# A change to a kernel

A Trainium2 kernel in raw Bass. Each change is traced through the code before it is run; then its result is given, and at the end why.

## The inputs

The reference program's inputs, by name, type and shape:

~~~text
x: float32 [8, 512, 256]
ctx_1024: float32 [8, 1024, 256]
mask_BxSxS2_bk0: bool [8, 512, 1024]
L0_xattn_w_q: float32 [256, 256]
L0_xattn_w_k: float32 [256, 256]
L0_xattn_w_v: float32 [256, 256]
L0_xattn_w_o: float32 [256, 256]
L0_ffn_w_router: float32 [256]
L0_ffn_W_qkv: float32 [768, 256]
L0_ffn_W_out: float32 [256, 256]
L0_ffn_g1: float32 [256]
L0_ffn_g2: float32 [256]
L0_ffn_W1: float32 [682, 256]
L0_ffn_W2: float32 [682, 256]
L0_ffn_W3: float32 [256, 682]
~~~

## The kernel

This version passes the check below. Parts that the changes do not touch are left out, as marked.

~~~python
from contextlib import ExitStack
import concourse.bass as bass
from concourse import mybir
P = 128
B = 8
S = 512
SK = 1024
D = 256
H = 16
HD = D // H
KC = D // P
QT = S // P
KT = SK // P
M2 = 2
H8 = H // M2
G = 4
HG = H // G
NPAIR = 6
K_PART = [0, 0, 0, 1, 1, 2]
Q_PART = [0, 1, 2, 0, 1, 0]
K_RUNS = [(0, 0, 3, 1), (1, 3, 2, 1), (2, 5, 1, 1)]
Q_RUNS = [(0, 0, 2, 3), (0, 5, 1, 1), (1, 1, 2, 3), (2, 2, 1, 1)]
N_RUNS = len(K_RUNS) + len(Q_RUNS)
ROW_MASK = NPAIR * HD
ROW_MAX = ROW_MASK + 1
ROWS = ROW_MAX + 3
CAP = 128
DFF = 682
FT = 6
BIG = 2.0 ** 30
SAFE = 60.0
LN_EPS = 1e-5
RMS_EPS = 1e-6
# ... lines 34 to 37 left out
ALU = mybir.AluOpType
ACT = mybir.ActivationFunctionType
AX = mybir.AxisListType
def take(eng, sem, n=1):
    eng.wait_ge(sem, n)
    eng.sem_inc(sem, -n)
def program(nc, io, out):
    dram = lambda name, shape, dt: nc.dram_tensor(name, shape, dt, kind="Internal").ap()
# ... lines 46 to 49 left out
    with ExitStack() as top:
        sb = lambda name, shape, dt=F32: top.enter_context(nc.sbuf_tensor(name, shape, dt))
        bank = [top.enter_context(nc.psum_tensor(f"bank{i}", [P, 512], F32)) for i in range(4, 8)]
        pair_bank = [top.enter_context(nc.psum_tensor(f"pair_bank{i}", [P, 2, 512], F32)) for i in range(2)]
# ... lines 54 to 61 left out
def project_phase(nc, top, io, ks_dram, qs_dram, v_dram, banks, ident, flags, flags_i, ones3):
    with ExitStack() as ctx:
        sb = lambda name, shape, dt=F32: ctx.enter_context(nc.sbuf_tensor(name, shape, dt))
        sem = lambda name: top.enter_context(nc.semaphore(name))
# ... lines 66 to 116 left out
        USE = {"k00": 0, "k01": 1, "k10": 2, "k11": 3, "v0": 4, "v1": 5, "v2": 6, "v3": 7,
# ... lines 118 to 121 left out
        def part(i, kind, m, half, j):
            return parts_q[i][m][:, j, :] if kind == "q" else parts_k[i][m][:, j, half * 512:(half + 1) * 512]
# ... lines 124 to 126 left out
            def weights(w, src, s):
                sp.dma_start(w[:], src.rearrange("(c p) n -> p c n", p=P)).then_inc(s, 16)
            def load(b, i):
                take(sp, ctx_free)
                sp.dma_start(ctx_sb[i][:], io["ctxT"][b].rearrange("(c p) k -> p c k", p=P)).then_inc(ctx_in[i], 16)
                take(sp, x_free)
                sp.dma_start(x_sb[i][:], io["x"][b].rearrange("(t p) d -> p t d", p=P)).then_inc(x_in[i], 16)
                take(sp, mask_free)
                sp.dma_start(mask_u8[i][:], io["mask"][b].rearrange("(t p) k -> p t k", p=P)).then_inc(mask_in[i], 16)
            def store_parts(b, i, m, parts, dst, runs):
                blocks = dst[b, m, 0:ROW_MASK].rearrange("(r d) h k -> (d h) r k", d=HD)
                for j, r0, n, step in runs:
                    src = parts[:, j, :].unsqueeze(1)
                    sp.dma_start(blocks[:, r0:r0 + (n - 1) * step + 1:step, :],
                                 src.broadcast_to([P, n, src.shape[2]])).then_inc(parts_stored[i], 16)
# ... lines 142 to 203 left out
                    def head_part(n):
                        kind, m, half = qk_tiles[n]
                        take(act, qk_ready)
                        nc.scalar.activation(part(i, kind, m, half, 0), tile_bank(kind, m, half), ACT.Copy
                                             ).then_inc(head_part_ready, 1)
                    def middle_part(n):
                        kind, m, half = qk_tiles[n]
                        take(act, rest_ready)
                        nc.scalar.activation(part(i, kind, m, half, 1), rest[n % 3][:], ACT.Copy).then_inc(mid_ready, 1)
                    def mask_sum(t):
                        nc.scalar.activation(mask_bf[:, t], mask_u8[i][:, t], ACT.Copy, accum_out=masked[:, t:t + 1])
# ... lines 215 to 227 left out
                    def v_tiles(n):
                        take(act, v_ready)
                        nc.scalar.activation(v_sb[:, 2 * n:2 * n + 2, :], banks[USE[f"v{n}"]], ACT.Copy
                                             ).then_inc(bank_free[USE[f"v{n}"]], 1)
# ... lines 232 to 273 left out
                    def rest_and_max(n):
                        kind, m, half = qk_tiles[n]
                        take(dve, head_part_ready)
                        take(dve, rest_used)
                        nc.vector.tensor_tensor(rest[n % 3][:], tile_bank(kind, m, half), part(i, kind, m, half, 0),
                                                ALU.subtract).then_inc(rest_ready, 1)
                        nc.vector.tensor_reduce(absmax[:, n:n + 1], tile_bank(kind, m, half), op=ALU.max, axis=AX.X,
                                                apply_absolute_value=True).then_inc(tile_free(kind, m, half), 1)
# ... lines 282 to 335 left out
            def use_bank(name):
                take(pe, bank_free[USE[name]])
                return banks[USE[name]]
            with pe.Fori(0, B // 2) as bb:
                for i in range(2):
                    def project(kind, m, half):
                        w, src = (wq, xnT) if kind == "q" else (wk, ctx_sb[i])
                        dst = use_bank(f"q{m}" if kind == "q" else f"k{m}{half}")
                        for kc in range(KC):
                            last = nc.tensor.matmul(dst, w[:, kc, m * P:(m + 1) * P],
                                                    src[:, kc, half * 512:(half + 1) * 512],
                                                    start=(kc == 0), stop=(kc == KC - 1))
                            if kind == "q" and m == 0 and kc == 0:
                                last.then_inc(maskbf_free, 1)
                        last.then_inc(qk_ready, 1)
# ... lines 351 to 391 left out
def maximum_phase(nc, top, io, ks_dram, qs_dram, mask_dram, pair_bank, bank, ident, flags_i):
    with ExitStack() as ctx:
        sb = lambda name, shape, dt=F32: ctx.enter_context(nc.sbuf_tensor(name, shape, dt))
        sem = lambda name: top.enter_context(nc.semaphore(name))
# ... lines 396 to 491 left out
def main_phase(nc, top, io, out, ks_dram, qs_dram, v_dram, mask_dram, pair_bank, bank, ident, flags_i, ones3):
    o_bank, misc = bank[0:2], bank[2:4]
    with ExitStack() as ctx:
        sb = lambda name, shape, dt=F32: ctx.enter_context(nc.sbuf_tensor(name, shape, dt))
        sem = lambda name: top.enter_context(nc.semaphore(name))
# ... lines 497 to 509 left out
        wout = sb("wout", [P, G, D])
        w1, w2 = (sb(n, [P, KC, FT * P]) for n in ("w1", "w2"))
        w3 = sb("w3", [P, FT, D])
        wr_b, g1_b, g2_b = (sb(n, [P, D]) for n in ("wr_b", "g1_b", "g2_b"))
        iota_r = sb("iota_r", [P, CAP])
        before = sb("before", [P, QT, S], BF16)
# ... lines 516 to 574 left out
        N_W = 1 + 1 + 4 + 1 + 1 + 2 + 3
        @block.sync
        def _(sp):
            general = sp.value_load(flags_i[0:1, 0:1], min_val=0, max_val=1)
            def load_group(b, g):
                m, h0 = g // (G // M2), (g % (G // M2)) * HG
                take(sp, group_free)
                sp.dma_start(ks[0:ROW_MAX, g], ks_dram[b, m, 0:ROW_MAX, h0:h0 + HG, :]).then_inc(group_in[g], 16)
                sp.dma_start(qs[0:ROWS, g], qs_dram[b, m, :, h0:h0 + HG, :]).then_inc(group_in[g], 16)
                take(sp, v_in_free)
                src = v_dram[b].rearrange("(t p) n -> p t n", p=P)[:, :, g * HG * HD:(g + 1) * HG * HD]
                sp.dma_start(v_in_sb[g % 2][:], src).then_inc(v_in[g % 2], 16)
            def compact(g):
                if g == 0:
                    take(sp, ot_free)
                take(sp, opad_ready)
                r0 = (g % 2) * HG * HD
                for j in range(HG):
                    sp.dma_start(o_t[r0 + HD * j:r0 + HD * (j + 1), g // 2], o_pad[32 * j:32 * j + HD, g]
                                 ).then_inc(ot_ready, 16)
            def load_mask(b):
                with sp.If(general == 1):
                    take(sp, maskfix_free)
                    sp.dma_start(mask_fix[:], mask_dram[b].rearrange("(t p) k -> p t k", p=P)).then_inc(maskfix_in, 16)
            def load_x(b):
                take(sp, xres_free)
                sp.dma_start(x1[:], io["x"][b].rearrange("(t p) d -> p t d", p=P)).then_inc(xres_in, 16)
            def store(b):
                take(sp, out_ready)
                sp.dma_start(out[b].rearrange("(t p) d -> p t d", p=P), out_sb[:]).then_inc(out_stored, 16)
# ... lines 605 to 612 left out
            for j in range(HG):
                sp.dma_start(wout[32 * j:32 * j + HD], wout_rows[j]).then_inc(w_in, 16)
            sp.dma_start(w1[:, :, 0:DFF], io["w1T"].rearrange("(c p) n -> p c n", p=P)).then_inc(w_in, 16)
            sp.dma_start(w2[:, :, 0:DFF], io["w2T"].rearrange("(c p) n -> p c n", p=P)).then_inc(w_in, 16)
            full = DFF // P
# ... lines 618 to 650 left out
        def _(pool):
            def spread_v(g):
                take(pool, v_in[g % 2], 16)
                take(pool, va_free)
                nc.gpsimd.tensor_copy(va[:, :, g, :, 0:HD], v_in_sb[g % 2][:].rearrange("p t (h d) -> p t h d", h=HG)
                                      ).then_inc(va_ready, 1)
                pool.drain().then_inc(v_in_free, 1)
            nc.gpsimd.memset(va[:].rearrange("p t g h c -> p (t g h) c")[:, :, HD:32], 1.0)
            nc.gpsimd.memset(v_s[:, :, HD:32], 1.0)
            nc.gpsimd.memset(wout[:], 0.0)
            nc.gpsimd.memset(w1[:, :, DFF:], 0.0)
            nc.gpsimd.memset(w2[:, :, DFF:], 0.0)
            nc.gpsimd.memset(w3[:, DFF // P], 0.0)
# ... lines 664 to 684 left out
            def rms(col):
                take(pool, ms_ready)
                nc.gpsimd.tensor_scalar(ms[:, col + 1:col + 2], ms[:, col:col + 1], 1.0 / D, RMS_EPS, ALU.mult, ALU.add)
                pool.drain()
                nc.gpsimd.tensor_tensor(ms[:, col:col + 1], ms[:, col + 1:col + 2], neg_half[:, 0:1], ALU.pow
                                        ).then_inc(rms_ready, 1)
            def norm():
                take(pool, var2_ready)
                nc.gpsimd.tensor_scalar(veps[:], mv[:, :, 1], LN_EPS, None, ALU.add)
                pool.drain()
                nc.gpsimd.tensor_tensor(rstd[:], veps[:], neg_half[:], ALU.pow).then_inc(rstd2_ready, 1)
            def make_base():
                take(pool, y_ready)
                take(pool, base_free)
                nc.gpsimd.tensor_tensor(base[:], x1[:], y[:], ALU.add).then_inc(base_ready, 1)
                pool.drain().then_inc(xres_free, 1)
            def batch(first, last):
                norm()
                spread_v(3)
                rms(0)
                if not first:
                    rms(2)
                if not last:
                    spread_v(0)
                    spread_v(1)
                make_base()
                if not last:
                    spread_v(2)
# ... lines 713 to 723 left out
        def act_step(act, s):
            for pr in range(2):
                take(act, s_ready[pr])
                nc.scalar.activation(probs[s % 2][:, 2 * pr:2 * pr + 2, :], pair_bank[pr][:], ACT.Exp,
                                     scale=HD ** -0.5).then_inc(s_read[pr], 1)
        def act_ffn(act, stage):
            if stage == "selT":
                take(act, selT_ready)
                nc.scalar.activation(sel_t[:], misc[1][:], ACT.Copy).then_inc(misc_free[1], 1)
                act.drain().then_inc(selT_sb, 1)
            elif stage == "spread":
                take(act, spread_ready)
                nc.scalar.activation(all_scores[:], misc[1][:], ACT.Copy).then_inc(misc_free[1], 1)
                act.drain().then_inc(all_ready, 1)
            elif stage == "hid2T":
                take(act, hid2T_ready)
                nc.scalar.activation(hid_t[:], misc[1][:, 0:KC * CAP].rearrange("p (c k) -> p c k", c=KC), ACT.Copy
                                     ).then_inc(misc_free[1], 1)
                act.drain().then_inc(hid2T_sb, 1)
            elif stage == "hidT":
                take(act, hidT_ready)
                nc.scalar.activation(hid_t[:], misc[1][:, 0:KC * CAP].rearrange("p (c k) -> p c k", c=KC), ACT.Copy
                                     ).then_inc(misc_free[1], 1)
                act.drain().then_inc(hidT_sb, 1)
            elif stage == "qv":
                take(act, qv_ready)
                nc.scalar.activation(q_t[:], misc[1][:, 0:KC * CAP].rearrange("p (c k) -> p c k", c=KC), ACT.Copy)
                nc.scalar.activation(v_s[:, :, 0:HD], misc[1][:, D:2 * D].rearrange("p (h d) -> p h d", h=H), ACT.Copy).then_inc(misc_free[1], 1)
                act.drain().then_inc(qv_sb, 1)
            elif stage == "exp":
                take(act, scm_ready)
                nc.scalar.activation(sc[:], sc[:], ACT.Exp, scale=HD ** -0.5).then_inc(p_ready, 1)
            elif stage.startswith("pT"):
# ... lines 757 to 760 left out
                if n == 3:
                    act.drain().then_inc(pT_sb, 1)
            elif stage in ("u0", "u1"):
                r = int(stage[1])
                take(act, u_ready)
                take(act, sig_used)
                nc.scalar.activation(sig[r][:], misc[0][:, 0:3 * P], ACT.Exp, scale=-1.0)
                nc.scalar.activation(up[r][:], misc[0][:, 0:3 * P], ACT.Copy).then_inc(misc_free[0], 1)
            elif stage in ("w0", "w1"):
                r = int(stage[1])
                take(act, w_ready)
# ... lines 772 to 775 left out
        def _(act):
            def batch(parts):
                for s in range(G * KT):
                    act_step(act, s)
                    for part, stage, at in ACT_SLOT:
                        if at == s and part in parts:
                            act_ffn(act, stage)
            batch("")
            batch("A")
            with act.Fori(2, B) as b:
                batch("AB")
            for stage in ACT_END:
                act_ffn(act, stage)
        def normalised(dve, dst, src, free):
            nc.vector.tensor_copy(o_sb[:], src[:]).then_inc(free, 1)
            dve.drain()
            nc.vector.transpose(den[:], o_sb[:])
            dve.drain()
            nc.vector.reciprocal(inv[:], den[:].rearrange("p (c r) -> p c r", r=32)[:, :, HD])
            dve.drain()
            nc.vector.tensor_copy(den[:].rearrange("p (c r) -> p c r", r=32), inv[:].unsqueeze(2).broadcast_to([P, S // 32, 32]))
            dve.drain()
            nc.vector.transpose(den_rows[:], den[:])
            dve.drain()
            return nc.vector.tensor_tensor(dst, o_sb[:], den_rows[:], ALU.mult)
        def group_end(dve, g):
            dve.drain()
            take(dve, o_ready)
            dve.sem_inc(group_free, 1)
            dve.sem_inc(va_free, 1)
            normalised(dve, o_pad[:, g], o_bank[g % 2], o_free).then_inc(opad_ready, 1)
        def square_sum(dve, src, col):
            nc.vector.scalar_tensor_tensor(out=prod, in0=src, scalar=1.0, in1=src, op0=ALU.mult, op1=ALU.mult,
                                           accum_out=ms[:, col:col + 1])
            dve.drain().then_inc(ms_ready, 1)
# ... lines 811 to 937 left out
            def batch(parts):
                for part, stage in DVE_ORDER:
                    if part == "group":
                        group_end(dve, stage)
                    elif part in parts:
                        dve_ffn(dve, stage)
            batch("")
            take(dve, consts)
            batch("A")
            with dve.Fori(2, B) as b:
                batch("AB")
            for stage in DVE_END:
                dve_ffn(dve, stage)
        def scores(pe, s, general, first):
            g, t = s // KT, s % KT
            if t == 0:
                take(pe, group_in[g], 32)
            if general and s == 0:
                if not first:
                    take(pe, s_read[0])
                    take(pe, s_read[1])
                    pe.sem_inc(maskfix_free, 1)
                take(pe, maskfix_in, 16)
            for pr in range(2):
                if s > 0 or (not first and not general):
                    take(pe, s_read[pr])
                for e in range(2):
                    j = 2 * pr + e
                    last = nc.tensor.matmul(pair_bank[pr][:, e], ks[0:ROWS, g, j, t * P:(t + 1) * P],
                                            qs[0:ROWS, g, j, :], start=True, stop=not general)
                    if general:
                        for n in range(QT):
                            last = nc.tensor.matmul(pair_bank[pr][:, e, n * P:(n + 1) * P],
                                                    mask_fix[:, n, t * P:(t + 1) * P], lower[:],
                                                    start=False, stop=(n == QT - 1))
                last.then_inc(s_ready[pr], 1)
        def values(pe, s):
            g, t = s // KT, s % KT
            if t == 0:
                take(pe, va_ready)
                take(pe, o_free)
            for j in range(HG):
                last = nc.tensor.matmul(o_bank[g % 2][32 * j:32 * j + 32], va[:, t, g, j], probs[s % 2][:, j],
                                        start=(t == 0), stop=(t == KT - 1))
            if t == KT - 1:
                last.then_inc(o_ready, 1)
        def pe_attention(pe, parts, general, first=False):
            for s in range(G * KT):
                scores(pe, s, general, first)
                if s > 0 or not first:
                    values(pe, (s - 1) % (G * KT))
                for part, stage, at in PE_SLOT:
                    if at == s and part in parts:
                        pe_ffn(pe, stage)
        def transposes(dst, srcs):
            for n, src in enumerate(srcs):
                last = nc.tensor.transpose(dst[:, n * P:(n + 1) * P], src, ident[:])
            return last
        def product(dst, pairs):
            for n, (a, c) in enumerate(pairs):
                last = nc.tensor.matmul(dst, a, c, start=(n == 0), stop=(n == len(pairs) - 1))
            return last
        def pe_ffn(pe, stage):
            if stage in ("wo0", "wo1", "wo2", "wo3"):
                t = int(stage[2])
                pr, e = t // 2, t % 2
                if t == 0:
                    take(pe, ot_ready, 16 * G * HG)
                if e == 0:
                    take(pe, misc_free[pr])
                last = product(misc[pr][:, e * D:(e + 1) * D], [(o_t[:, c, t * P:(t + 1) * P], wo[:, c]) for c in range(KC)])
                if e == 1:
                    last.then_inc(wo_ready, 1)
            elif stage == "spread":
                take(pe, score_ready)
                take(pe, misc_free[1])
                transposes(misc[1], [score[:, t:t + 1].broadcast_to([P, P]) for t in range(QT)]).then_inc(spread_ready, 1)
            elif stage == "gather":
                take(pe, sel_ready)
                take(pe, misc_free[1])
                product(misc[1][:, 0:D], [(sel[:, t], y[:, t]) for t in range(QT)]).then_inc(gather_ready, 1)
            elif stage == "selT":
                take(pe, misc_free[1])
                transposes(misc[1], [sel[:, t] for t in range(QT)]).then_inc(selT_ready, 1)
            elif stage == "hid2T":
                take(pe, hid2_ready)
                take(pe, misc_free[1])
                transposes(misc[1], [x_keep[:, c * P:(c + 1) * P] for c in range(KC)]).then_inc(hid2T_ready, 1)
            elif stage == "hidT":
                take(pe, hid_ready)
                take(pe, misc_free[1])
                transposes(misc[1], [hid[:, c * P:(c + 1) * P] for c in range(KC)]).then_inc(hidT_ready, 1)
            elif stage == "q":
                take(pe, hidT_sb)
                take(pe, misc_free[1])
                for n in range(2):
                    product(misc[1][:, n * CAP:(n + 1) * CAP],
                            [(wqkv[:, c, n * P:(n + 1) * P], hid_t[:, c]) for c in range(KC)])
            elif stage == "v":
                product(misc[1][:, D:2 * D], [(hid_t[:, c], wqkv[:, c, 2 * D:3 * D]) for c in range(KC)]
                        ).then_inc(qv_ready, 1)
            elif stage in ("k0", "k1"):
                n = int(stage[1])
                if n == 0:
                    take(pe, misc_free[0])
                last = product(misc[0][:, n * CAP:(n + 1) * CAP],
                               [(wqkv[:, c, D + n * P:D + (n + 1) * P], hid_t[:, c]) for c in range(KC)])
                if n == 1:
                    last.then_inc(k_ready, 1)
            elif stage in ("sc0", "sc1"):
                m = int(stage[2])
                if m == 0:
                    take(pe, kb_ready)
                    take(pe, qv_sb)
                for e in range(2):
                    take(pe, misc_free[e])
                    nc.tensor.matmul(misc[e][:], q_t[:, m], k_block[:, m, 4 * e:4 * e + 4, :], start=True, stop=True
                                     ).then_inc(sc_ready, 1)
            elif stage in ("pT0", "pT1"):
                m = int(stage[2])
                if m == 0:
                    take(pe, p_ready)
                for e in range(2):
                    take(pe, misc_free[e])
                    h0 = 8 * m + 4 * e
                    transposes(misc[e], [sc[:, h] for h in range(h0, h0 + 4)]).then_inc(pT_ready, 1)
            elif stage in ("pv0", "pv1"):
                r = int(stage[2])
                if r == 0:
                    take(pe, pT_sb)
                    take(pe, misc_free[0])
                for g in range(2 * r, 2 * r + 2):
                    for j in range(HG):
                        last = nc.tensor.matmul(misc[0][32 * j:32 * j + 32, g * CAP:(g + 1) * CAP], v_s[:, HG * g + j],
                                                p_t[:, HG * g + j], start=True, stop=True)
                if r == 1:
                    last.then_inc(pv_ready, 1)
            elif stage.startswith("wout"):
                g = int(stage[4])
                if g == 0:
                    take(pe, os_ready)
                    take(pe, misc_free[0])
                last = nc.tensor.matmul(misc[0][:, 0:D], os_t[:, g], wout[:, g], start=(g == 0), stop=(g == G - 1))
                if g == G - 1:
                    last.then_inc(att_ready, 1)
            elif stage in ("u0", "u1", "w0", "w1a", "w1b"):
                r = int(stage[1])
                if stage == "u0":
                    take(pe, hid2T_sb)
                w, i, ready = (w1, 0, u_ready) if stage[0] == "u" else (w2, 1, w_ready)
                tiles = {"w1a": (0, 1), "w1b": (2,)}.get(stage, (0, 1, 2))
                if 0 in tiles:
                    take(pe, misc_free[i])
                for f in tiles:
                    last = product(misc[i][:, f * P:(f + 1) * P],
                                   [(w[:, c, (3 * r + f) * P:(3 * r + f + 1) * P], hid_t[:, c]) for c in range(KC)])
                if 2 in tiles:
                    last.then_inc(ready, 1)
            elif stage in ("down0", "down1"):
                r = int(stage[4])
                take(pe, gate_ready)
                if r == 0:
                    take(pe, misc_free[0])
                for f in range(3 * r, 3 * r + 3):
                    last = nc.tensor.matmul(misc[0][:, 0:D], gate[:, f], w3[:, f], start=(f == 0), stop=(f == FT - 1))
                if r == 1:
                    last.then_inc(ff_ready, 1)
            elif stage in ("scat1", "scat0"):
                pr = int(stage[4])
                if pr == 1:
                    take(pe, delta_ready)
                    take(pe, selT_sb)
                take(pe, misc_free[pr])
                for e in range(2):
                    t = 2 * pr + e
                    last = nc.tensor.matmul(misc[pr][:, e * D:(e + 1) * D], sel_t[:, t * P:(t + 1) * P], att[:],
                                            start=True, stop=True)
                last.then_inc(scat_ready, 1)
        @block.tensor
        def _(pe):
            in_general = pe.value_load(flags_i[0:1, 0:1], min_val=0, max_val=1)
            pe.wait_ge(rows_set, 16)
            take(pe, lower_set)
            def batches(general):
                pe_attention(pe, "", general, first=True)
                pe.wait_ge(w_in, 16 * N_W)
                pe_attention(pe, "A", general)
                with pe.Fori(2, B) as b:
                    pe_attention(pe, "AB", general)
                take(pe, s_read[0])
                take(pe, s_read[1])
                values(pe, G * KT - 1)
            with pe.If(in_general == 1):
                batches(True)
            with pe.Else():
                batches(False)
            for stage in PE_END:
                pe_ffn(pe, stage)
PE_SLOT = [("B", "pv0", 1), ("B", "pv1", 1), ("B", "selT", 2), ("A", "wo0", 3), ("A", "wo1", 4), ("A", "wo2", 5),
           ("A", "wo3", 6), ("B", "wout0", 7), ("B", "wout1", 8), ("A", "spread", 9), ("B", "wout2", 10),
           ("B", "wout3", 11), ("A", "gather", 13), ("A", "hidT", 15), ("A", "q", 16), ("A", "v", 17), ("A", "k0", 18), ("A", "k1", 18),
           ("B", "hid2T", 18), ("B", "u0", 19), ("B", "w0", 20), ("B", "u1", 21), ("B", "w1a", 22), ("B", "w1b", 23),
           ("A", "sc0", 24), ("A", "sc1", 25), ("B", "down0", 26), ("B", "down1", 27),
           ("B", "scat1", 28), ("B", "scat0", 29), ("A", "pT0", 30), ("A", "pT1", 31)]
ACT_SLOT = [("B", "selT", 2), ("A", "spread", 9), ("A", "hidT", 15), ("A", "qv", 17),
            ("B", "hid2T", 18), ("B", "u0", 19), ("B", "w0", 20), ("B", "u1", 21), ("B", "w1", 23), ("A", "exp", 28),
            ("A", "pT0", 30), ("A", "pT1", 30), ("A", "pT2", 31), ("A", "pT3", 31)]
DVE_ORDER = [("B", "base"), ("B", "os"), ("A", "x1"), ("A", "y"), ("A", "rank"), ("A", "hid"), ("group", 0),
             ("B", "hid2"), ("A", "k_block"), ("group", 1), ("B", "gate0"), ("B", "gate1"), ("A", "softmax"),
             ("B", "delta"), ("group", 2), ("B", "out"), ("A", "keep"), ("group", 3)]
PE_END = ["pv0", "pv1", "selT", "wo0", "wo1", "wo2", "wo3", "wout0", "wout1", "spread", "wout2", "wout3", "gather",
          "hidT", "q", "v", "k0", "k1", "hid2T", "sc0", "sc1", "u0", "w0", "u1", "w1a", "w1b", "pT0", "pT1", "pv0", "pv1",
          "down0", "down1", "scat1", "scat0", "wout0", "wout1", "wout2", "wout3", "selT", "hid2T",
          "u0", "w0", "u1", "w1a", "w1b", "down0", "down1", "scat1", "scat0"]
ACT_END = ["selT", "spread", "hidT", "qv", "hid2T", "u0", "w0", "u1", "w1", "exp", "pT0", "pT1", "pT2", "pT3",
           "selT", "hid2T", "u0", "w0", "u1", "w1"]
DVE_END = ["base", "os", "x1", "y", "rank", "hid", "hid2", "k_block", "softmax", "gate0", "gate1", "keep", "os",
           "delta", "out", "hid2", "base", "gate0", "gate1", "delta", "out"]
def kernel(**inputs):
    import numpy as np
    import concourse.bacc as bacc
    from concourse import mybir
    from concourse.bass_utils import run_bass_kernel_spmd
    c = np.ascontiguousarray
    a = {k: np.asarray(v) for k, v in inputs.items()}
    def head_minor(w):
        return c(w.reshape(M2, H8, HD, D).transpose(0, 2, 1, 3).reshape(D, D).T)
    arrays = {
        "x": c(a["x"]),
        "ctxT": c(a["ctx_1024"].transpose(0, 2, 1)),
        "mask": c(a["mask_BxSxS2_bk0"]),
        "wqT": head_minor(a["L0_xattn_w_q"]),
        "wkT": head_minor(a["L0_xattn_w_k"]),
        "wvT": c(a["L0_xattn_w_v"].T),
        "woT": c(a["L0_xattn_w_o"].T),
        "w_router": c(a["L0_ffn_w_router"]),
        "wqkvT": c(a["L0_ffn_W_qkv"].T),
        "woutT": c(a["L0_ffn_W_out"].T),
        "g1": c(a["L0_ffn_g1"]),
        "g2": c(a["L0_ffn_g2"]),
        "w1T": c(a["L0_ffn_W1"].T),
        "w2T": c(a["L0_ffn_W2"].T),
        "w3T": c(a["L0_ffn_W3"].T),
    }
    nc = bacc.Bacc("TRN2", target_bir_lowering=False, num_devices=1)
    io = {n: nc.dram_tensor(f"in_{n}", v.shape, mybir.dt.from_np(v.dtype), kind="ExternalInput").ap()
          for n, v in arrays.items()}
    out = nc.dram_tensor("out_dram", (B, S, D), mybir.dt.float32, kind="ExternalOutput").ap()
    program(nc, io, out)
    r = run_bass_kernel_spmd(nc, [{f"in_{n}": v for n, v in arrays.items()}], core_ids=[0])
    return r.results[0]["out_dram"]
~~~

## The check

Each version is built for the chip and then run in the instruction-level simulator with its race detector on. The run must end, and the outputs must be finite and agree with the reference within bounds. A version can fail by a data race, a semaphore race, a deadlock, NaN or inf, wrong values, a read of memory that it has not written, or a refusal by the build. The simulator fills memory that was never written with NaN and refuses most reads of bytes that still belong to an earlier tile.

## Change 1, to the kernel above

~~~diff
--- before.py
+++ after.py
@@ -1139,9 +1139,9 @@
            ("B", "hid2T", 18), ("B", "u0", 19), ("B", "w0", 20), ("B", "u1", 21), ("B", "w1a", 22), ("B", "w1b", 23),
            ("A", "sc0", 24), ("A", "sc1", 25), ("B", "down0", 26), ("B", "down1", 27),
            ("B", "scat1", 28), ("B", "scat0", 29), ("A", "pT0", 30), ("A", "pT1", 31)]
-ACT_SLOT = [("B", "selT", 2), ("A", "spread", 9), ("A", "hidT", 15), ("A", "qv", 17),
+ACT_SLOT = [("B", "pT3", 0), ("B", "selT", 2), ("A", "spread", 9), ("A", "hidT", 15), ("A", "qv", 17),
             ("B", "hid2T", 18), ("B", "u0", 19), ("B", "w0", 20), ("B", "u1", 21), ("B", "w1", 23), ("A", "exp", 28),
-            ("A", "pT0", 30), ("A", "pT1", 30), ("A", "pT2", 31), ("A", "pT3", 31)]
+            ("A", "pT0", 30), ("A", "pT1", 30), ("A", "pT2", 31)]
 DVE_ORDER = [("B", "base"), ("B", "os"), ("A", "x1"), ("A", "y"), ("A", "rank"), ("A", "hid"), ("group", 0),
              ("B", "hid2"), ("A", "k_block"), ("group", 1), ("B", "gate0"), ("B", "gate1"), ("A", "softmax"),
              ("B", "delta"), ("group", 2), ("B", "out"), ("A", "keep"), ("group", 3)]
~~~

### Trace

1. The diff has one hunk, in the scalar engine's table. `("B", "pT3", 0)` is added at the head of `ACT_SLOT`, and `("A", "pT3", 31)` is removed from its tail. This touches the copy out of `misc[1]` for the fourth transpose group, the `act.drain().then_inc(pT_sb, 1)` that follows it, and whatever `pT_ready`/`misc_free` lines sit in the omitted 757 to 760. `ACT_END`, `PE_SLOT` and `PE_END` are unchanged.

2. First trips on the scalar engine. `batch("")` runs no stage. `batch("A")` runs `pT0` and `pT1` at step 30 and `pT2` at step 31; previously `pT3` followed there. The first trip of `act.Fori(2, B)` runs `batch("AB")`, so after `act_step(act, 0)` it now runs `pT3`, which gives `pT_sb` its first increment.

3. Does the delay block the tensor engine inside the loop? At step 31, `pT1` writes `misc[0]` and then `misc[1]`, after `take(pe, misc_free[e])`. The tensor engine then enters the next trip: `scores(0)` takes `s_read`, given by the scalar engine's step 31, and increments `s_ready`. The scalar engine's step 0 consumes that and then runs `pT3`. Only at slot 1 does the tensor engine meet `pv0`, with `take(pe, pT_sb)`. The scalar engine therefore needs nothing beyond `scores(0)`, and the tensor engine can supply it. No cycle arises here.

4. Is `misc[1]` or the `p_t` data exposed in that window? The next printed tensor write to `misc[1]` is `selT` at slot 2, behind `take(pe, misc_free[1])` and behind `pv0`, which already waited for `pT_sb`. The increment sits on a drain after the copy, and the Trainium skill's PSUM page says a drain waits for the engine to go fully idle, so `p_t` is complete when `pv0` reads it. The exact increment of `misc_free` in the copy is in omitted lines, but the `pT_sb` wait alone orders the copy before `selT`. That window is closed.

5. Middle trip, b = 4: step 0 runs `pT3` for the softmax of trip 3, slot 1 of the tensor engine consumes it, and steps 30 and 31 run `pT0`, `pT1` and `pT2` of trip 4. Each trip makes one increment and one take, so the value returns to 0.

6. Last trip, b = 7: step 0 finishes trip 6's `pT3`; step 31 ends with `pT2`. Trip 7's fourth copy is still owed. Which line performs it? After the loop the scalar engine runs `for stage in ACT_END`, whose list begins `"selT", "spread", "hidT"`. Its only `pT3` is the fourteenth entry, which follows the tail's own `pT0`, `pT1` and `pT2`. No stage before `selT` supplies the owed copy.

7. Count `pT_sb`. Before the change: one increment in `batch("A")`, six in the loop, one in `ACT_END`, eight in all. Takes by `pv0`: six in the loop (slot 1, part B) and two in `PE_END`, eight in all. After the change: zero in `batch("A")`, six in the loop, one in `ACT_END`, seven in all, against eight takes. The printed increment is guarded by `if n == 3`, so `pT2` gives none.

8. Follow the tail. The tensor engine finishes its loop, runs `values(G * KT - 1)`, leaves the If or Else and starts `PE_END` with `pv0`. Six increments have been taken by six loop trips, so `pT_sb` is 0 and it waits. The scalar engine starts `ACT_END` with `selT`: `take(act, selT_ready)`. Six `selT` transposes in the loop were matched by six takes, so `selT_ready` is 0. The seventh comes from the third entry of `PE_END`, after `pv0`. Could the scalar engine get past it? No: `act_ffn` opens the stage with that wait, and the instruction stream is in order. Tensor waits for scalar, and scalar waits for tensor.

9. Both branches of `flags_i` call the same `batches`, so the mask case does not alter the count. The vector engine's tail is partly omitted; its waits cannot add a `pT3` to the scalar stream.

10. Weighing: the loop trips stay ordered, and no earlier race or unwritten read emerges from the printed lines. The missing seventh copy in the tail is certain on every schedule, and the forecast is that the run stops there with the tensor engine at `pT_sb` and the scalar engine at `selT_ready`: a deadlock.

Verdict before the run: it deadlocks (chance of passing: 2 in 100).

### Result

The version deadlocked.

~~~text
DeadlockException: Deadlock detected!
simulate(): machine quiescent with 5 timeline(s) still parked — deadlock:
  Core 0: PE waits for ACT, ACT waits for PE.
  The program has branches, so an instruction said to be still to come may never run.
  Core 0: PE is stuck at I-8512 (EventSemaphore, just before kernel.py:1071): pT_sb (Sem223) is 0 and must be >= 1. ACT I-3199 (Drain, just before kernel.py:732) would add 1, but comes 40 instructions after I-3144, where ACT is stuck.
  Core 0: ACT is stuck at I-3144 (EventSemaphore, just before kernel.py:732): selT_ready (Sem207) is 0 and must be >= 1. PE I-8536 (Matmult, kernel.py:994) would add 1, but comes 22 instructions after I-8512, where PE is stuck; 1 more instruction would add to it.
  Core 0: PL is stuck at I-2451 (EventSemaphore, just before kernel.py:693): var2_ready (Sem197) is 0 and must be >= 1. DVE I-3730 (Drain, just before kernel.py:831) would add 1, but comes 30 instructions after I-3697, where DVE is stuck.
  Core 0: DVE is stuck at I-3697 (EventSemaphore, just before kernel.py:790): pv_ready (Sem224) is 0 and must be >= 1. PE I-8530 (Matmult, kernel.py:1071) would add 1, but comes 17 instructions after I-8512, where PE is stuck; 1 more instruction would add to it.
  Core 0: SP is stuck at I-2257 (EventSemaphore, just before kernel.py:604): out_ready (Sem238) is 0 and must be >= 1. DVE I-3860 (Drain, just after kernel.py:917) would add 1, but comes 142 instructions after I-3697, where DVE is stuck; 1 more instruction would add to it.
~~~

## Trying a fix

Steps 6 to 8 found it: PE at I-8512 on `pT_sb` (Sem223) and ACT at I-3144 on `selT_ready` (Sem207) are the two waits of step 8. The repair must supply the last trip's owed `pT3` ahead of `selT` in `ACT_END`.

~~~diff
--- before.py
+++ after.py
@@ -1150,5 +1150,5 @@
           "down0", "down1", "scat1", "scat0", "wout0", "wout1", "wout2", "wout3", "selT", "hid2T",
           "u0", "w0", "u1", "w1a", "w1b", "down0", "down1", "scat1", "scat0"]
-ACT_END = ["selT", "spread", "hidT", "qv", "hid2T", "u0", "w0", "u1", "w1", "exp", "pT0", "pT1", "pT2", "pT3",
+ACT_END = ["pT3", "selT", "spread", "hidT", "qv", "hid2T", "u0", "w0", "u1", "w1", "exp", "pT0", "pT1", "pT2", "pT3",
            "selT", "hid2T", "u0", "w0", "u1", "w1"]
 DVE_END = ["base", "os", "x1", "y", "rank", "hid", "hid2", "k_block", "softmax", "gate0", "gate1", "keep", "os",
~~~

With `pT3` first in `ACT_END`, `pT_sb` gets eight increments for eight takes, and the first `pv0` of `PE_END` is served before the scalar engine waits for `selT_ready`. The owed copy needs only transposes that `pT1` issued at slot 31 of the last trip. The delayed copy inside the loop remains. The left-out lines 757 to 760 are the residual risk, since they likely hold the waits and increments of the copy, but the order of the stages is unchanged. Chance of passing: 95 in 100.

The patched version passed the check.

The run confirms that the owed copy was the fault, with eight increments of `pT_sb` for eight takes; the patched version was not run on a chip. The patch cures the fault and gives up no part of the deferral inside the loop. That the copy "needs only transposes that `pT1` issued" rests on left-out lines 757 to 760. A call `act_ffn(act, "pT3")` between the loop and the `ACT_END` loop would serve as well.

## Why change 1 failed

Each engine meets its waits in the order in which the code writes them, and every take must be matched by an increment that can still come. Before the change, `("A", "pT3", 31)` finished each batch's copies within its own trip, so the loop left one increment for the first wait of `PE_END`. A chip would hang too: the Trainium skill's page "Debugging Trainium Hangs" lists unsatisfiable semaphore waits as a cause.

The trace in hindsight. The forecast was right, by the real cause. Steps 6 to 8 decided it, and their count holds when recounted from the tables. Step 4 left the `misc_free` increment to omitted lines and relied on the printed drain. The result bears out step 9: the vector engine is parked behind the tensor engine and adds no cause of its own. The patched version keeps `pT3` at slot 0, so the deferral inside the loop is shown to pass the check.

To carry over. When a stage is deferred into the next loop trip, check that the code after the loop runs the last trip's stage before the first wait there that depends on it, and count the increments and takes of its semaphore; the count alone does not show the order.
